# A change to a kernel

A Trainium2 kernel in Tile for eight cores. Each change is traced through the code before it is run; then its result is given, and at the end why.

## The inputs

From the reference program:

~~~python
kernel_name = 'mk_macaron_d1_jaxref_r8_a60bdd'
~~~

The reference program's inputs, by name, type and shape, before any split over the cores:

~~~text
L0_attn_x: bfloat16 [1, 2048, 128]
L0_attn_wq: bfloat16 [128, 128]
L0_attn_w_down: bfloat16 [128, 64]
L0_attn_wk_up: bfloat16 [64, 128]
L0_attn_wv_up: bfloat16 [64, 128]
L0_attn_wo: bfloat16 [128, 128]
L0_ffn_in_proj_w: bfloat16 [384, 128]
L0_ffn_in_proj_b: bfloat16 [384]
L0_ffn_out_proj_w: bfloat16 [128, 128]
L0_ffn_out_proj_b: bfloat16 [128]
L0_ffn_ln1_g: bfloat16 [128]
L0_ffn_ln1_b: bfloat16 [128]
L0_ffn_ln2_g: bfloat16 [128]
L0_ffn_ln2_b: bfloat16 [128]
L0_ffn_wg: bfloat16 [128, 8]
L0_ffn_w1: bfloat16 [8, 128, 512]
L0_ffn_b1: bfloat16 [8, 512]
L0_ffn_w2: bfloat16 [8, 512, 128]
L0_ffn_b2: bfloat16 [8, 128]
~~~

## The kernel

This version passes the check below.

~~~python
import numpy as np
import ml_dtypes
import concourse.bass as bass
from concourse import mybir
from contextlib import ExitStack
BF = mybir.dt.bfloat16
F32 = mybir.dt.float32
U32 = mybir.dt.uint32
ALU = mybir.AluOpType
AF = mybir.ActivationFunctionType
ALL = [list(range(8))]
CORES = ("core_a", "core_b", "hbm")
SCALE = float(1.0 / np.sqrt(np.float32(8.0)))
def input_shard_spec():
    return {
        "L0_ffn_w1": (CORES, None, None),
        "L0_ffn_w2": (CORES, None, None),
        "L0_ffn_b1": (CORES, None),
        "L0_ffn_b2": (CORES, None),
    }
def _shared_table():
    p = np.arange(128)
    ident = np.eye(128)
    center = np.eye(128) - 1.0 / 128
    both = []
    for j in (p % 4, p // 2 % 4):
        both.append(((j[:, None] == j[None]) & (p[:, None] < p[None])).astype(float))
        both.append((j[:, None] == np.arange(4)[None]).astype(float))
    perm = np.zeros((128, 128))
    perm[p, p // 8 * 8 + p % 4 * 2 + p // 4 % 2] = 1
    head = (p[:, None] // 8 % 8 == np.arange(8)[None]).astype(float)
    iota = np.tile(np.arange(8.0), (128, 1))
    return np.concatenate([ident, center, both[0], both[2], perm, both[1], both[3], head, iota], 1).astype(np.float32)
def _core_table():
    p = np.arange(128)
    inv = 1.0 / 10000.0 ** (np.arange(0, 8, 2, dtype=np.float32) / 8)
    freq = inv[(p % 8) // 2]
    out = np.zeros((8, 128, 896), np.float32)
    for c in range(8):
        for a in range(2):
            tok = ((4 * a + p % 4) * 256 + 32 * c + p // 4).astype(np.float32)
            ang = (tok[None] * freq[:, None]).astype(np.float32)
            out[c, :, a * 256 : a * 256 + 128] = np.cos(ang)
            out[c, :, a * 256 + 128 : a * 256 + 256] = np.sin(ang)
        out[c, 0, 512:640] = np.where(p // 16 > c, -30000.0, 0.0)
        out[c, 64, 512:640] = out[c, 0, 512:640]
        for f, jj in enumerate((p % 4, p // 2 % 4)):
            for r in range(8):
                for j in range(4):
                    out[c, r * 4 + j, 640 + 128 * f : 768 + 128 * f] = (j < jj) | ((j == jj) & (r < c))
    return out
def kernel(tc, ins, outs):
    nc = tc.nc
    I = {k.replace("L0_ffn_", "").replace("L0_attn_", "a_"): v for k, v in ins.items()}
    out = outs[0]
    bf = ml_dtypes.bfloat16
    shared_d = nc.inline_tensor(_shared_table().astype(bf), name="shared_tab")
    core_d = nc.inline_tensor(_core_table().astype(bf), name="core_tab")
    E = mybir.EngineType
    with ExitStack() as es:
        es.enter_context(tc.manual_schedule(engines={E.PE, E.Activation, E.DVE, E.Pool}))
        wp = es.enter_context(tc.sbuf_pool(name="wp", bufs=1))
        sp = es.enter_context(tc.sbuf_pool(name="sp", bufs=2))
        pp = es.enter_context(tc.sbuf_pool(name="pp", bufs=10))
        psS = es.enter_context(tc.psum_pool(name="psS", bufs=3))
        psA = es.enter_context(tc.psum_pool(name="psA", bufs=1))
        psM = es.enter_context(tc.psum_pool(name="psM", bufs=1))
        def W(shape, dt=BF, name=None):
            return wp.tile(shape, dt, name=name)
        def M(dt=F32, wide=True):
            n = 512 if dt == F32 else 1024
            if wide:
                return psS.tile([128, 2 * n], dt, name="S", tag="S")
            return psM.tile([128, n], dt, name="m", tag="m")
        sh = W([128, 664], BF, "sh")
        nc.scalar.dma_start(out=sh[:], in_=shared_d[:, :])
        ident, center, perm = sh[:, 0:128], sh[:, 128:256], sh[:, 512:640]
        before = sh[:, 256:384], sh[:, 384:512]
        page = sh[:, 640:644], sh[:, 644:648]
        head, iota = sh[:, 648:656], sh[:, 656:664]
        wv_s, ow_s = W([128, 128], BF, "wv_s"), W([128, 128], BF, "ow_s")
        nc.scalar.dma_start(out=ow_s[:], in_=I["out_proj_w"][:, :])
        nc.scalar.dma_start(out=wv_s[:], in_=I["in_proj_w"][256:384, :])
        w1_s, w2_s = W([128, 512], BF, "w1_s"), W([128, 4, 128], BF, "w2_s")
        nc.scalar.preload_act_table_set("natural_log_exp_and_others")
        pid = nc.sync.partition_id()
        xv = I["a_x"][0].rearrange("(a j r i) d -> r a i j d", a=2, r=8, i=32)
        x_in = []
        for a in range(2):
            t = W([128, 128], BF, f"x{a}")
            nc.sync.dma_start(out=t[:], in_=xv[bass.ds(pid, 1), a])
            x_in.append(t)
        nc.sync.dma_start(out=w1_s[:], in_=I["w1"][0])
        nc.sync.dma_start(out=w2_s[:], in_=I["w2"][0].rearrange("(f p) k -> p f k", p=128))
        ct = W([128, 896], BF, "ct")
        nc.sync.dma_start(out=ct[:], in_=core_d[bass.ds(pid, 1)].rearrange("o p f -> (o p) f"))
        maskK, prior = ct[:, 512:640], (ct[:, 640:768], ct[:, 768:896])
        rowsO, rowsG, rowsB = (W([128, 128], BF, "rows" + n) for n in "OGB")
        for t in (rowsO, rowsG, rowsB):
            nc.vector.memset(t[:], 0.0)
        nc.gpsimd.dma_start(out=rowsO[0:1, :], in_=I["in_proj_b"][256:384].unsqueeze(0))
        nc.gpsimd.dma_start(out=rowsO[1:2, :], in_=I["out_proj_b"][:].unsqueeze(0))
        nc.gpsimd.dma_start(out=rowsG[0:1, :], in_=I["ln1_g"][:].unsqueeze(0))
        nc.gpsimd.dma_start(out=rowsG[1:2, :], in_=I["ln1_b"][:].unsqueeze(0))
        nc.gpsimd.dma_start(out=rowsB[0:4, :], in_=I["b1"][0].rearrange("(f p) -> f p", p=128))
        nc.gpsimd.dma_start(out=rowsB[4:5, :], in_=I["b2"][:, :])
        nc.gpsimd.dma_start(out=rowsB[5:6, :], in_=I["ln2_g"][:].unsqueeze(0))
        nc.gpsimd.dma_start(out=rowsB[6:7, :], in_=I["ln2_b"][:].unsqueeze(0))
        eps = W([128, 1], F32, "eps")
        nc.vector.memset(eps[:], 1e-5)
        mhalf = W([128, 1], F32, "mhalf")
        nc.vector.memset(mhalf[:], -0.5)
        warm_s = W([128, 512], BF, "warm_s")
        nc.vector.memset(warm_s[:], 0.0)
        ones = W([128, 128], BF, "ones")
        nc.vector.memset(ones[:], 1.0)
        onesH = W([128, 4, 32], BF, "onesH")
        nc.vector.memset(onesH[:], 0.0)
        for hh in range(4):
            nc.vector.memset(onesH[:, hh, 8 * hh : 8 * hh + 8], 1.0)
        wg_s = W([128, 8], BF, "wg_s")
        nc.sync.dma_start(out=wg_s[:], in_=I["wg"][:, :])
        wq_s, wd_s = W([128, 128], BF, "wq_s"), W([128, 64], BF, "wd_s")
        wkv_s, wo_s = W([64, 2, 128], BF, "wkv_s"), W([128, 128], BF, "wo_s")
        nc.sync.dma_start(out=wd_s[:], in_=I["a_w_down"][:, :])
        nc.sync.dma_start(out=wkv_s[:, 0, :], in_=I["a_wk_up"][:, :])
        nc.sync.dma_start(out=wkv_s[:, 1, :], in_=I["a_wv_up"][:, :])
        nc.sync.dma_start(out=wq_s[:], in_=I["a_wq"][:, :])
        nc.sync.dma_start(out=wo_s[:], in_=I["a_wo"][:, :])
        W12all = W([128, 8, 128], BF, "W12all")
        b12all = W([128, 128], BF, "b12all")
        Call = [[W([128, 8], BF, f"C{f}{a}") for a in range(2)] for f in range(2)]
        Kall = [W([128, 8, 128], BF, f"K{a}") for a in range(2)]
        Vall = [W([128, 8, 128], BF, f"V{a}") for a in range(2)]
        Fall = [W([64, 8, 2, 128], BF, f"F{a}") for a in range(2)]
        nc.gpsimd.memset(b12all[:].bitcast(F32), 0.0)
        for f in range(2):
            for a in range(2):
                nc.vector.memset(Call[f][a][:], 0.0)
        ohT = [[W([128, 128], BF, f"ohT{f}{a}") for a in range(2)] for f in range(2)]
        for f in range(2):
            for a in range(2):
                nc.gpsimd.memset(ohT[f][a][:].bitcast(F32), 0.0)
        shared_outs = [W12all, b12all, *Call[0], *Call[1], *Kall, *Vall, *Fall]
        cc = es.enter_context(
            tc.collective(replica_groups=ALL, shared_outs=[t[:] for t in shared_outs], sems=12)
        )
        sem_of = {id(t): cc.sems[n] for n, t in enumerate(shared_outs)}
        def gather(dst, src, pattern, to=None, **kw):
            s = sem_of[id(dst)]
            inc = 0
            for t, f in zip(to or [dst[:]], src if isinstance(src, list) else [src]):
                inc += cc.remote_dma_broadcast_einops(t, f, remote_sem=s, repeat=pattern, **kw)
            cc.wait_inc(s, inc, acquire=[dst[:]])
        Qf = [W([128, 2, 4, 128], BF, f"Qf{a}") for a in range(2)]
        Vp = [W([128, 8, 4, 4, 32], BF, f"Vp{a}") for a in range(2)]
        for n in range(3):
            nc.vector.memset(Vp[0][:, 2 * n : 2 * n + 2], 0.0)
        nc.gpsimd.memset(Vp[1][:].rearrange("p x g h c -> p (x g h c)").bitcast(F32), 0.0)
        ident32 = W([128, 128], F32, "ident32")
        nc.vector.tensor_copy(ident32[:], ident)
        center32 = W([128, 128], F32, "center32")
        nc.vector.tensor_copy(center32[:], center)
        perm32 = W([128, 128], F32, "perm32")
        nc.gpsimd.tensor_copy(perm32[:], perm)
        head32 = W([128, 8], F32, "head32")
        nc.gpsimd.tensor_copy(head32[:], head)
        iota32 = W([128, 8], U32, "iota32")
        nc.vector.tensor_copy(iota32[:], iota)
        owT = W([128, 128], BF, "owT")
        M1 = W([128, 128], F32, "M1")
        cols = W([128, 2], F32, "cols")
        biasbc = W([128, 128], F32, "biasbc")
        g1c, b1c = cols[:, 0:1], cols[:, 1:2]
        def row(rows, n):
            return ident[:, n : n + 1].to_broadcast([128, 128]), rows[:]
        wg32 = W([128, 8], F32, "wg32")
        w12, b12 = W([128, 128], BF, "w12"), W([1, 128], BF, "b12")
        rep = W([128, 4, 128], F32, "rep")
        g1b, b1b, g2h, b2h = (rep[:, n, :] for n in range(4))
        wqk = W([128, 4, 128], BF, "wqk")
        wvv = W([128, 128], BF, "wvv")
        def fold():
            owT_p = M(BF)
            nc.tensor.transpose(owT_p[:, 0:128], ow_s[:], ident)
            nc.vector.tensor_copy(owT[:], owT_p[:, 0:128])
            wf_p = M()
            nc.tensor.matmul(wf_p[:, 0:128], wv_s[:], owT[:], start=True, stop=True)
            G = W([128, 128], F32, "G")
            nc.vector.tensor_tensor(G[:], wf_p[:, 0:128], ident32[:], op=ALU.add)
            nc.vector.memset(Vp[0][:, 6:8], 0.0)
            yield
            M1_p = M()
            nc.tensor.matmul(M1_p[:, 0:128], center32[:], G[:], start=True, stop=True)
            nc.vector.tensor_copy(M1[:], M1_p[:, 0:128])
            yield
            rowsO_p = M(BF)
            nc.tensor.transpose(rowsO_p[:, 0:128], rowsO[:], ident)
            bvb = W([128, 1], BF, "bvb")
            nc.scalar.copy(bvb[:], rowsO_p[:, 0:1])
            bias_p = M()
            nc.tensor.matmul(bias_p[:, 0:128], bvb[:].to_broadcast([128, 128]), owT[:], start=True, stop=False)
            nc.tensor.matmul(bias_p[:, 0:128], *row(rowsO, 1), start=False, stop=True)
            nc.scalar.copy(biasbc[:], bias_p[:, 0:128])
            yield
        def setup():
            w1T_p = M(BF)
            for f in range(4):
                nc.tensor.transpose(w1T_p[:, f * 128 : f * 128 + 128], w1_s[:, f * 128 : f * 128 + 128], ident)
            w1T = W([128, 512], BF, "w1T")
            nc.scalar.copy(w1T[:], w1T_p[:, 0:512])
            yield
            w12_p = M()
            for f in range(4):
                nc.tensor.matmul(w12_p[:, 0:128], w1T[:, f * 128 : f * 128 + 128], w2_s[:, f, :], start=f == 0, stop=f == 3)
            nc.scalar.copy(w12[:], w12_p[:, 0:128])
            gather(W12all, w12[:], "R p f -> S p R f")
            rowsG_p = M(BF)
            nc.tensor.transpose(rowsG_p[:, 0:128], rowsG[:], ident)
            nc.scalar.copy(cols[:], rowsG_p[:, 0:2])
            nc.scalar.copy(wg32[:], wg_s[:])
            yield
            colB_p = M(BF)
            nc.tensor.transpose(colB_p[:, 0:128], rowsB[:], ident)
            colsb = W([128, 4], BF, "colsb")
            nc.scalar.copy(colsb[:], colB_p[:, 0:4])
            rep_p = M()
            for n, src in enumerate((row(rowsG, 0), row(rowsG, 1), row(rowsB, 5), row(rowsB, 6))):
                nc.tensor.matmul(rep_p[:, n * 128 : n * 128 + 128], *src, start=True, stop=True)
            b12_p = M()
            for f in range(4):
                nc.tensor.matmul(b12_p[0:1, 0:128], colsb[:, f : f + 1], w2_s[:, f, :], start=f == 0, stop=False)
            nc.tensor.matmul(b12_p[0:1, 0:128], ident[:, 4:5], rowsB[:], start=False, stop=True)
            yield
            nc.scalar.copy(b12[:], b12_p[0:1, 0:128])
            gather(b12all, b12[:], "R p f -> S (R p) f", to=[b12all[0:8]])
            nc.scalar.copy(rep[:, 0:2, :].rearrange("p a b -> p (a b)"), rep_p[:, 0:256])
            nc.scalar.mul(rep[:, 2:4, :].rearrange("p a b -> p (a b)"), rep_p[:, 256:512], 0.5)
            yield
            wdT_p = M(BF)
            nc.tensor.transpose(wdT_p[0:64, 0:128], wd_s[:], ident)
            wdT = W([64, 128], BF, "wdT")
            nc.scalar.copy(wdT[:], wdT_p[0:64, 0:128])
            wkv_p = M()
            nc.tensor.matmul(wkv_p[:, 0:256], wdT[:], wkv_s[:].rearrange("p a b -> p (a b)"), start=True, stop=True)
            nc.scalar.copy(wvv[:], wkv_p[:, 128:256])
            nc.scalar.copy(wqk[:, 0, :], wkv_p[:, 0:128])
            nc.scalar.copy(wqk[:, 2, :], wq_s[:])
            yield
            for w in (0, 2):
                pair = lambda n: wqk[:, n, :].rearrange("p (m two) -> p m two", two=2)
                nc.scalar.mul(pair(w + 1)[:, :, 0], pair(w)[:, :, 1], -1.0)
                nc.scalar.copy(pair(w + 1)[:, :, 1], pair(w)[:, :, 0])
            yield
        def moments(src, nm):
            s6 = sp.tile([128, 6], F32, name="s6")
            nc.vector.bn_stats(s6[:], src)
            mv = sp.tile([128, 2], F32, name="mv" + nm)
            nc.vector.bn_aggr(mv[:], s6[:])
            return mv
        def rsqrt(mv, nm, pool):
            r = sp.tile([128, 1], F32, name="r" + nm)
            if pool:
                nc.gpsimd.tensor_tensor(r[:], mv[:, 1:2], eps[:], op=ALU.add)
                nc.gpsimd.tensor_tensor(r[:], r[:], mhalf[:], op=ALU.pow)
            else:
                nc.scalar.activation(r[:], mv[:, 1:2], AF.Ln, bias=eps[:])
                nc.scalar.activation(r[:], r[:], AF.Exp, scale=-0.5)
            return r[:]
        def ffn(f, a, xin, idn, dst, shadow, pool):
            def m(dt=F32):
                return M(dt, wide=not shadow)
            def rstd(mv, nm, bit):
                return rsqrt(mv, nm, pool & bit)
            def copy(o, i):
                if shadow and f:
                    nc.vector.tensor_copy(o, i)
                else:
                    nc.scalar.copy(o, i)
            xT_p = m(BF if idn is ident else F32)
            nc.tensor.transpose(xT_p[:, 0:128], xin, idn)
            xT = sp.tile([128, 128], F32, name="xT")
            copy(xT[:], xT_p[:, 0:128])
            mv0 = moments(xin, "0")
            yield
            r0 = rstd(mv0, "0", 1)
            yield
            z = m()
            nc.tensor.matmul(z[:, 0:128], xT[:], M1[:], start=True, stop=True)
            yield
            u = sp.tile([128, 128], F32, name="u")
            nc.vector.scalar_tensor_tensor(u[:], z[:, 0:128], r0, biasbc[:], op0=ALU.mult, op1=ALU.add)
            mv1 = moments(u[:], "1")
            m1 = mv1[:, 0:1]
            yield
            r1 = rstd(mv1, "1", 1)
            yield
            n1 = sp.tile([128, 128], F32, name="n1")
            nc.vector.tensor_scalar(n1[:], u[:], m1, r1, op0=ALU.subtract, op1=ALU.mult)
            yield
            nT_p = m()
            nc.tensor.transpose(nT_p[:, 0:128], n1[:], ident32[:])
            yield
            yT = sp.tile([128, 128], F32, name="yT")
            nc.vector.tensor_scalar(yT[:], nT_p[:, 0:128], g1c, b1c, op0=ALU.mult, op1=ALU.add)
            yield
            lg = m()
            nc.tensor.matmul(lg[:, 0:8], yT[:], wg32[:], start=True, stop=True)
            yTb = sp.tile([128, 128], BF, name="yTb")
            (nc.vector.tensor_copy if shadow else nc.scalar.copy)(yTb[:], yT[:])
            yield
            wideP = not shadow
            def experts(h, P):
                nc.tensor.matmul(P, yTb[:], W12all[:, 4 * h : 4 * h + 4, :].rearrange("p e k -> p (e k)"), start=True, stop=True)
            if wideP:
                P = [psS.tile([128, 8, 128], F32, name="S", tag="S") for h in range(2)]
                for h in range(2):
                    experts(h, P[h][:, 0:4, :].rearrange("p e k -> p (e k)"))
                yield
            mx = sp.tile([128, 8], F32, name="mx")
            nc.vector.max(mx[:], lg[:, 0:8])
            ix = sp.tile([128, 8], U32, name="ix")
            nc.vector.max_index(ix[:], mx[:], lg[:, 0:8])
            oh = sp.tile([128, 8], BF, name="oh")
            nc.vector.tensor_tensor(oh[:], iota32[:], ix[:, 0:1].to_broadcast([128, 8]), op=ALU.is_equal)
            nmx = sp.tile([128, 1], F32, name="nmx")
            nc.vector.tensor_scalar(nmx[:], mx[:, 0:1], -1.0, None, op0=ALU.mult)
            lgs = lg[:, 0:8]
            if shadow:
                lgs = sp.tile([128, 8], F32, name="lgs")
                nc.vector.tensor_copy(lgs[:], lg[:, 0:8])
                lgs = lgs[:]
            if not shadow:
                oh32 = sp.tile([128, 8], F32, name="oh32")
                nc.vector.tensor_tensor(oh32[:], iota32[:], ix[:, 0:1].to_broadcast([128, 8]), op=ALU.is_equal)
            yield
            ex = sp.tile([128, 8], F32, name="ex")
            es_ = sp.tile([128, 1], F32, name="es_")
            nc.scalar.activation(ex[:], lgs, AF.Exp, bias=nmx[:], accum_out=es_[:])
            cnt = M(wide=False)
            nc.tensor.matmul(cnt[0:4, 0:8], page[f], oh[:], start=True, stop=True)
            cs = sp.tile([4, 8], BF, name="cs")
            nc.vector.tensor_copy(cs[:], cnt[0:4, 0:8])
            gather(Call[f][a], cs[:], "R p f -> S (R p) f", to=[Call[f][a][0:32]])
            ohT_p = M(wide=False)
            nc.tensor.matmul(ohT_p[0:8, 0:128], oh[:], ident, start=True, stop=True)
            yield
            (nc.vector.tensor_copy if shadow else nc.scalar.copy)(ohT[f][a][0:8, :], ohT_p[0:8, 0:128])
            y1 = sp.tile([128, 128], F32, name="y1")
            nc.gpsimd.tensor_tensor(y1[:], n1[:], g1b, op=ALU.mult)
            nc.gpsimd.tensor_tensor(y1[:], y1[:], b1b, op=ALU.add)
            xb = sp.tile([128, 128], F32, name="xb")
            nc.gpsimd.tensor_tensor(xb[:], xin, b2h, op=ALU.add)
            gate = sp.tile([128, 1], F32, name="gate")
            nc.vector.reciprocal(gate[:], es_[:])
            yield
            pm = [sp.tile([128, 4, 128], BF, name=f"pm{h}") for h in range(2)]
            def chosen(h, P):
                nc.vector.tensor_tensor(
                    pm[h][:], P, oh[:, 4 * h : 4 * h + 4].unsqueeze(2).to_broadcast([128, 4, 128]), op=ALU.mult
                )
            if not shadow:
                for e in range(4):
                    nc.scalar.mul(pm[1][:, e, :], P[1][:, e, :], oh32[:, 4 + e : 5 + e])
                chosen(0, P[0][:, 0:4, :])
                yield
            else:
                for h in range(2):
                    P = m()
                    experts(h, P[:, 0:512])
                    yield
                    chosen(h, P[:, 0:512].rearrange("p (e k) -> p e k", e=4))
                    yield
            osel_p = m()
            for e in range(8):
                nc.tensor.matmul(osel_p[:, 0:128], ident, pm[e // 4][:, e % 4, :], start=e == 0, stop=False)
            nc.tensor.matmul(osel_p[:, 0:128], ohT[f][a][:], b12all[:], start=False, stop=True)
            yield
            if shadow:
                osel = sp.tile([128, 128], F32, name="osel")
                nc.vector.tensor_copy(osel[:], osel_p[:, 0:128])
                osel = osel[:]
            else:
                osel = osel_p[:, 0:128]
            yield
            loc = M(wide=False)
            nc.tensor.matmul(loc[:, 0:8], before[f], oh[:], start=True, stop=False)
            if a == 1:
                nc.tensor.matmul(loc[:, 0:8], ones[:], Call[f][0][:], start=False, stop=False)
            nc.tensor.matmul(loc[:, 0:8], prior[f], Call[f][a][:], start=False, stop=True)
            yield
            kj = sp.tile([128, 8], F32, name="kj")
            keep = sp.tile([128, 1], F32, name="keep")
            nc.vector.scalar_tensor_tensor(kj[:], loc[:, 0:8], 256.0, oh[:], op0=ALU.is_lt, op1=ALU.mult, accum_out=keep[:])
            gk = sp.tile([128, 1], F32, name="gk")
            nc.vector.tensor_tensor(gk[:], keep[:], gate[:], op=ALU.mult)
            u2 = sp.tile([128, 128], F32, name="u2")
            nc.vector.scalar_tensor_tensor(u2[:], osel, gk[:], y1[:], op0=ALU.mult, op1=ALU.add)
            mv2 = moments(u2[:], "2")
            m2 = mv2[:, 0:1]
            yield
            r2 = rstd(mv2, "2", 2)
            t = sp.tile([128, 128], F32, name="t")
            nc.vector.scalar_tensor_tensor(t[:], u2[:], m2, g2h, op0=ALU.subtract, op1=ALU.mult)
            yield
            nc.vector.scalar_tensor_tensor(dst, t[:], r2, xb[:], op0=ALU.mult, op1=ALU.add)
            yield
        x1 = [W([128, 128], F32, f"x1{a}") for a in range(2)]
        x2 = [W([128, 128], F32, f"x2{a}") for a in range(2)]
        y3 = [W([128, 128], BF, f"y3{a}") for a in range(2)]
        def qkv(a, shadow):
            def m(dt=F32):
                return M(dt, wide=not shadow)
            mv3 = moments(x1[a][:], "3")
            m3 = mv3[:, 0:1]
            yield
            r3 = rsqrt(mv3, "3", shadow)
            yield
            xn = sp.tile([128, 128], BF, name="xn")
            nc.vector.tensor_scalar(xn[:], x1[a][:], m3, r3, op0=ALU.subtract, op1=ALU.mult)
            yield
            xT_p = m(BF)
            nc.tensor.transpose(xT_p[:, 0:128], xn[:], ident)
            yield
            xnT = sp.tile([128, 128], BF, name="xnT")
            nc.vector.tensor_copy(xnT[:], xT_p[:, 0:128])
            yield
            k_p, q_p = m(), None if shadow else m()
            if shadow:
                q_p = k_p[:, 256:512]
            for w in range(4):
                dst = k_p[:, w * 128 : w * 128 + 128] if w < 2 else q_p[:, w * 128 - 256 : w * 128 - 128]
                nc.tensor.matmul(dst, wqk[:, w, :], xnT[:], start=True, stop=True)
            v_p = None
            if not shadow:
                v_p = m()
                nc.tensor.matmul(v_p[:, 0:128], xnT[:], wvv[:], start=True, stop=True)
            yield
            cs_ = ct[:, a * 256 : a * 256 + 256]
            abk = sp.tile([128, 256], F32, name="abk")
            nc.vector.tensor_tensor(abk[:], k_p[:, 0:256], cs_, op=ALU.mult)
            kx = sp.tile([128, 128], BF, name="kx")
            nc.vector.tensor_tensor(kx[:], abk[:, 0:128], abk[:, 128:256], op=ALU.add)
            gather(Kall[a], kx[:], "R p t -> S p R t")
            abq = sp.tile([128, 256], F32, name="abq")
            nc.vector.tensor_tensor(abq[:], q_p[:, 0:256], cs_, op=ALU.mult)
            qx = sp.tile([128, 4, 32], BF, name="qx")
            perm = lambda ap: ap.rearrange("p (i j) -> p j i", j=4)
            nc.vector.tensor_tensor(qx[:], perm(abq[:, 0:128]), perm(abq[:, 128:256]), op=ALU.add)
            yield
            if shadow:
                v_p = m()
                nc.tensor.matmul(v_p[:, 0:128], xnT[:], wvv[:], start=True, stop=True)
                yield
            v = sp.tile([128, 128], BF, name="v")
            if shadow:
                nc.vector.tensor_copy(v[:], v_p[:, 0:128])
            else:
                nc.scalar.copy(v[:], v_p[:, 0:128])
            gather(Vall[a], v[:], "R (i jh) f -> S (R i) jh f", sizes={"jh": 8, "i": 16})
            for gl in range(2):
                if gl and not shadow:
                    for hh in range(4):
                        nc.scalar.mul(Qf[a][:, 1, hh, :], qx[:].rearrange("p j i -> p (j i)"), head32[:, 4 + hh : 5 + hh])
                    continue
                nc.vector.tensor_tensor(
                    Qf[a][:, gl, :, :],
                    qx[:].rearrange("p j i -> p (j i)").unsqueeze(1).to_broadcast([128, 4, 128]),
                    head[:, 4 * gl : 4 * gl + 4].unsqueeze(2).to_broadcast([128, 4, 128]),
                    op=ALU.mult,
                )
            yield
            flat = Vp[a][:].rearrange("p x g h c -> p (x g) (h c)")
            vsrc = Vall[a][:].rearrange("p x (g c) -> p (x g) c", g=4)
            for hh in range(4):
                nc.vector.tensor_copy(flat[:, :, 40 * hh : 40 * hh + 8], vsrc[:, :, 8 * hh : 8 * hh + 8])
            yield
        def attend(a, fill):
            acc = psA.tile([128, 4, 128], F32, name="acc", tag="acc")
            blocks = [(b, j, h) for b in range(a + 1) for j in range(4) for h in range(2)]
            units = []
            two = []
            for blk in blocks:
                b, j, h = blk
                nj = 4 - j if b == a else 4
                if nj >= 3:
                    units.append(([(blk, 0), (blk, 2)], nj * 128, 1, []))
                    units.append(([(blk, 1), (blk, 3)], nj * 128, 1, [blk]))
                    if len(units) == 4:
                        units[1], units[2] = units[2], units[1]
                elif nj == 2:
                    units.append(([(blk, g) for g in (0, 1, 2, 3)], 256, 2, [blk]))
                else:
                    two.append(blk)
                    if len(two) == 2:
                        units.append(([(bk, g) for g in range(4) for bk in two], 128, 4, list(two)))
            where = {}
            started = []
            def qk(unit, boost):
                pieces, n, per, _ = unit
                S = psS.tile([128, 2, 512], F32, name="S", tag="S")
                if boost:
                    nc.tensor.matmul(S[:, 0, :], ones[:], warm_s[:], start=True, stop=True)
                half = len(pieces) // 2
                for step in range(2):
                    for q0 in range(half):
                        for q in (q0, q0 + half):
                            blk, g = pieces[q]
                            b, j, h = blk
                            diag = b == a
                            if step and not diag:
                                continue
                            rows = slice(0, 64) if g < 2 else slice(64, 128)
                            dst = S[:, q // per, (q % per) * n : (q % per) * n + n]
                            if step == 0:
                                nc.tensor.matmul(
                                    dst,
                                    Kall[b][rows].rearrange("p r (i x) -> p (r i) x", x=8)[:, :, 4 * h + j],
                                    Qf[a][rows, g % 2, :, 32 * (j if diag else 0) : 128],
                                    start=q % per == 0,
                                    stop=not diag,
                                    skip_group_check=True,
                                )
                            else:
                                nc.tensor.matmul(
                                    dst.rearrange("p (h c) -> p h c", h=4)[:, :, 0:32],
                                    maskK[rows],
                                    ones[rows].rearrange("p (h c) -> p h c", h=4),
                                    start=False,
                                    stop=True,
                                    skip_group_check=True,
                                )
                P = pp.tile([128, 2, 512], BF, name="P")
                nc.scalar.activation(P[:, :, 0 : per * n], S[:, :, 0 : per * n], AF.Exp, scale=SCALE)
                for q, (blk, g) in enumerate(pieces):
                    where[(blk, g)] = P[:, q // per, (q % per) * n : (q % per) * n + n]
            def pv(blk):
                b, j, h = blk
                j0 = j if b == a else 0
                for which in range(2):
                    for hh in range(4):
                        for g in range(4):
                            src = where[(blk, g)].rearrange("p (h c) -> p h c", h=4)[:, hh, :]
                            lhsT = Vp[b][:, 4 * h + j, g, hh, :] if which == 0 else onesH[:, hh, :]
                            nc.tensor.matmul(
                                acc[32 * g : 32 * g + 32, which, 32 * j0 : 128],
                                lhsT,
                                src,
                                start=not started and which == 0 and hh == 0,
                                stop=blk == blocks[-1] and which == 1 and hh == 3,
                                skip_group_check=True,
                            )
                started.append(blk)
            lag = 3
            for n in range(len(units) + lag):
                if n < len(units):
                    qk(units[n], a == 0)
                    fill()
                if n >= lag:
                    for blk in units[n - lag][3]:
                        pv(blk)
                fill()
            R = sp.tile([128, 128], F32, name="R")
            nc.vector.reciprocal(R[:], acc[:, 1, :])
            On = sp.tile([128, 128], BF, name="On")
            nc.vector.tensor_tensor(
                On[:].rearrange("p (i j two) -> p j i two", j=4, two=2),
                acc[:, 0, :].rearrange("p (j i two) -> p j i two", j=4, two=2),
                R[:].rearrange("p (j i two) -> p j i two", j=4, two=2),
                op=ALU.mult,
            )
            at_p = M(wide=False)
            nc.tensor.matmul(at_p[:, 0:128], perm32[:], x1[a][:], start=True, stop=False)
            nc.tensor.matmul(at_p[:, 0:128], On[:], wo_s[:], start=False, stop=True)
            nc.vector.tensor_copy(x2[a][:], at_p[:, 0:128])
        def finish(a):
            gather(Fall[a], y3[a][:], "R (ij two) f -> S ij R two f", sizes={"two": 2})
            ov = out[0].rearrange("(a j r i two) d -> a i j r (two d)", a=2, r=8, i=16, two=2)
            nc.sync.dma_start(out=ov[a], in_=Fall[a][:].rearrange("p r two d -> p r (two d)"))
        def run(gen):
            for _ in gen:
                pass
        def chain(*gens):
            for g in gens:
                yield from g
        def zipped(g0, g1, lead):
            n = 0
            for _ in g0:
                n += 1
                if n > lead:
                    next(g1, None)
        scratch = []
        def warm(n, cols=512):
            if not scratch:
                scratch.append(psA.tile([128, 4, 128], F32, name="acc", tag="acc"))
            for _ in range(n):
                nc.tensor.matmul(
                    scratch[0][:].rearrange("p a b -> p (a b)")[:, 0:cols], ones[:], warm_s[:, 0:cols], start=True, stop=True
                )
        first = chain(ffn(0, 0, x_in[0][:], ident, x1[0][:], False, 0), qkv(0, False))
        second = chain(ffn(0, 1, x_in[1][:], ident, x1[1][:], True, 2), qkv(1, True))
        prep = chain(fold(), setup())
        def go(order):
            for ch in order:
                if ch.isdigit():
                    warm(int(ch))
                else:
                    next({"a": first, "b": second, "s": prep}[ch], None)
        go("6s2a1s1a1sa1sba1asbaa1saasaaaaaba1abasbasb2a1a2a1a1a4aaa")
        assert next(prep, None) is None
        run(first)
        scratch.clear()
        attend(0, lambda: next(second, None))
        run(second)
        third = ffn(1, 0, x2[0][:], ident32[:], y3[0][:], True, 3)
        attend(1, lambda: next(third, None))
        run(third)
        finish(0)
        run(ffn(1, 1, x2[1][:], ident32[:], y3[1][:], False, 0))
        finish(1)
~~~

## The check

Each version is built for the chip and then run in the instruction-level simulator with its race detector on. The run must end, and the outputs must be finite and agree with the reference within bounds. A version can fail by a data race, a semaphore race, a deadlock, NaN or inf, wrong values, a read of memory that it has not written, or a refusal by the build. The simulator fills memory that was never written with NaN and refuses most reads of bytes that still belong to an earlier tile. Tile gives a tile its slot at its first write; tiles of one tag take their slots in the order in which the code first writes them, while other ready work may be reordered; a deadlock over slots is found when the kernel is built.

## Change 1, to the kernel above

~~~diff
--- before.py
+++ after.py
@@ -475,11 +475,9 @@
             for hh in range(4):
                 nc.vector.tensor_copy(flat[:, :, 40 * hh : 40 * hh + 8], vsrc[:, :, 8 * hh : 8 * hh + 8])
             yield
-        def attend(a, fill):
-            acc = psA.tile([128, 4, 128], F32, name="acc", tag="acc")
+        def plan(a):
             blocks = [(b, j, h) for b in range(a + 1) for j in range(4) for h in range(2)]
-            units = []
-            two = []
+            units, two = [], []
             for blk in blocks:
                 b, j, h = blk
                 nj = 4 - j if b == a else 4
@@ -494,14 +492,19 @@
                     two.append(blk)
                     if len(two) == 2:
                         units.append(([(bk, g) for g in range(4) for bk in two], 128, 4, list(two)))
-            where = {}
-            started = []
-            def qk(unit, boost):
-                pieces, n, per, _ = unit
+            return blocks, units
+        def attend(tiles, fill, ended, boost):
+            work = []
+            for a in tiles:
+                blocks, units = plan(a)
+                work += [(a, n, blocks, u) for n, u in enumerate(units)]
+            where, accs = {}, {}
+            def qk(a, n, unit):
+                pieces, cols, per, _ = unit
                 S = psS.tile([128, 2, 512], F32, name="S", tag="S")
-                if boost:
+                half = len(pieces) // 2
+                if boost(a, n):
                     nc.tensor.matmul(S[:, 0, :], ones[:], warm_s[:], start=True, stop=True)
-                half = len(pieces) // 2
                 for step in range(2):
                     for q0 in range(half):
                         for q in (q0, q0 + half):
@@ -511,7 +514,7 @@
                             if step and not diag:
                                 continue
                             rows = slice(0, 64) if g < 2 else slice(64, 128)
-                            dst = S[:, q // per, (q % per) * n : (q % per) * n + n]
+                            dst = S[:, q // per, (q % per) * cols : (q % per) * cols + cols]
                             if step == 0:
                                 nc.tensor.matmul(
                                     dst,
@@ -531,48 +534,57 @@
                                     skip_group_check=True,
                                 )
                 P = pp.tile([128, 2, 512], BF, name="P")
-                nc.scalar.activation(P[:, :, 0 : per * n], S[:, :, 0 : per * n], AF.Exp, scale=SCALE)
+                nc.scalar.activation(P[:, :, 0 : per * cols], S[:, :, 0 : per * cols], AF.Exp, scale=SCALE)
                 for q, (blk, g) in enumerate(pieces):
-                    where[(blk, g)] = P[:, q // per, (q % per) * n : (q % per) * n + n]
-            def pv(blk):
+                    where[(a, blk, g)] = P[:, q // per, (q % per) * cols : (q % per) * cols + cols]
+            def pv(a, blk, blocks):
                 b, j, h = blk
+                first = a not in accs
+                if first:
+                    accs[a] = psA.tile([128, 4, 128], F32, name="acc", tag="acc")
                 j0 = j if b == a else 0
                 for which in range(2):
                     for hh in range(4):
                         for g in range(4):
-                            src = where[(blk, g)].rearrange("p (h c) -> p h c", h=4)[:, hh, :]
+                            src = where[(a, blk, g)].rearrange("p (h c) -> p h c", h=4)[:, hh, :]
                             lhsT = Vp[b][:, 4 * h + j, g, hh, :] if which == 0 else onesH[:, hh, :]
                             nc.tensor.matmul(
-                                acc[32 * g : 32 * g + 32, which, 32 * j0 : 128],
+                                accs[a][32 * g : 32 * g + 32, which, 32 * j0 : 128],
                                 lhsT,
                                 src,
-                                start=not started and which == 0 and hh == 0,
+                                start=first and which == 0 and hh == 0,
                                 stop=blk == blocks[-1] and which == 1 and hh == 3,
                                 skip_group_check=True,
                             )
-                started.append(blk)
+                if blk == blocks[-1]:
+                    ended(a, accs[a])
             lag = 3
-            for n in range(len(units) + lag):
-                if n < len(units):
-                    qk(units[n], a == 0)
-                    fill()
-                if n >= lag:
-                    for blk in units[n - lag][3]:
-                        pv(blk)
-                fill()
+            for m in range(len(work) + lag):
+                if m < len(work):
+                    a, n, blocks, unit = work[m]
+                    qk(a, n, unit)
+                if m >= lag:
+                    a, n, blocks, unit = work[m - lag]
+                    for blk in unit[3]:
+                        pv(a, blk, blocks)
+                fill(m)
+        def normalized(a, acc):
+            On = sp.tile([128, 128], BF, name="On")
             R = sp.tile([128, 128], F32, name="R")
             nc.vector.reciprocal(R[:], acc[:, 1, :])
-            On = sp.tile([128, 128], BF, name="On")
             nc.vector.tensor_tensor(
                 On[:].rearrange("p (i j two) -> p j i two", j=4, two=2),
                 acc[:, 0, :].rearrange("p (j i two) -> p j i two", j=4, two=2),
                 R[:].rearrange("p (j i two) -> p j i two", j=4, two=2),
                 op=ALU.mult,
             )
+            return On
+        def residual(a, On):
             at_p = M(wide=False)
             nc.tensor.matmul(at_p[:, 0:128], perm32[:], x1[a][:], start=True, stop=False)
             nc.tensor.matmul(at_p[:, 0:128], On[:], wo_s[:], start=False, stop=True)
             nc.vector.tensor_copy(x2[a][:], at_p[:, 0:128])
+            yield
         def finish(a):
             gather(Fall[a], y3[a][:], "R (ij two) f -> S ij R two f", sizes={"two": 2})
             ov = out[0].rearrange("(a j r i two) d -> a i j r (two d)", a=2, r=8, i=16, two=2)
@@ -598,7 +610,7 @@
                     scratch[0][:].rearrange("p a b -> p (a b)")[:, 0:cols], ones[:], warm_s[:, 0:cols], start=True, stop=True
                 )
         first = chain(ffn(0, 0, x_in[0][:], ident, x1[0][:], False, 0), qkv(0, False))
-        second = chain(ffn(0, 1, x_in[1][:], ident, x1[1][:], True, 2), qkv(1, True))
+        second = chain(ffn(0, 1, x_in[1][:], ident, x1[1][:], False, 0), qkv(1, False))
         prep = chain(fold(), setup())
         def go(order):
             for ch in order:
@@ -606,15 +618,20 @@
                     warm(int(ch))
                 else:
                     next({"a": first, "b": second, "s": prep}[ch], None)
-        go("6s2a1s1a1sa1sba1asbaa1saasaaaaaba1abasbasb2a1a2a1a1a4aaa")
+        go("6s2a1s1a1sab1sbabasbabsababababababsababsbabsababababababababababab")
         assert next(prep, None) is None
         run(first)
+        run(second)
         scratch.clear()
-        attend(0, lambda: next(second, None))
-        run(second)
-        third = ffn(1, 0, x2[0][:], ident32[:], y3[0][:], True, 3)
-        attend(1, lambda: next(third, None))
-        run(third)
+        On = {}
+        third = []
+        def ended(a, acc):
+            On[a] = normalized(a, acc)
+            if a == 0:
+                third.append(chain(residual(0, On[0]), ffn(1, 0, x2[0][:], ident32[:], y3[0][:], True, 3)))
+        attend((0, 1), lambda m: third and next(third[0], None), ended, lambda a, n: a == 0)
+        run(residual(1, On[1]))
+        run(third[0])
         finish(0)
         run(ffn(1, 1, x2[1][:], ident32[:], y3[1][:], False, 0))
         finish(1)
~~~

### Trace

1. The diff, hunk by hunk.
 - `plan(a)` takes over the building of `blocks` and `units`.
 - `attend(tiles, ...)` runs both tiles through one `work` list. `n` in slices becomes `cols`, and `where` is keyed by `(a, blk, g)`.
 - `acc` (psA, one slot) is now created in `pv` at the first block of each tile, and `ended` is called at the last block.
 - `normalized` and `residual` are split out. `residual` uses psM tag `m`, one slot.
 - `second` becomes `ffn(0, 1, ..., False, 0)` and `qkv(1, False)`, so its `m()` tiles move from psM to psS tag `S`.
 - The `go` string is replaced, `run(second)` moves ahead of attention, and `third` is filled from inside `attend`.

2. PSUM space. An `S` tile is `2 * 512` fp32, which is 4 KiB or two banks. Three slots take six banks, and psA and psM take one each, giving eight. No pool size changes.

3. Plan and lag. For a=0 the units are 4 (j=0), 4 (j=1), 2 (j=2) and 1 (j=3), 11 in all. For a=1 they are 16 + 11 = 27. So `work` has 38 entries and m runs from 0 to 40. P tiles have 10 slots. A piece made at m is consumed at about m+3, or m+5 around the swapped units, so about six are live at once. Closed by `bufs=10`.

4. Does the second `acc` overwrite the first before it is read? `pv(0, last)` runs at m=13 and calls `ended(0, accs[0])`, which emits `nc.vector.reciprocal(R[:], acc[:, 1, :])` and the product. The first write of `accs[1]` comes at the next `pv`, for a=1, so the slot's readers are already emitted and depend on nothing later. `start` is set on `which == 0 and hh == 0` for each of four quadrants. On the Trainium skill's page PSUM that clears the whole bank for the quadrants written, so the later `which == 1` matmuls overwrite first and then add. Closed.

5. Can `run(residual(1, On[1]))` take psM while `third` holds it? Fills run from m=13 to m=40, 28 calls. `third` has 1 yield from `residual` and 22 from the shadow `ffn`, 23 in all. It is finished before `at_p` for tile 1 is written. Closed by that count.

6. Does `prep` finish within `go`? The string holds nine `s`. `fold` yields three times and `setup` six times. All work segments are run.

7. Slots of tag `S` under the new interleaving. Segments of the wide `ffn`:
 - F7 `nT_p`, F8 `yT`, F9 `lg`, F10 both `P` tiles;
 - F11 `mx`/`ix`/`oh`/`oh32` on VectorE;
 - F12 `ex`, `cnt`, `cs`, `ohT_p`;
 - F13 the `ohT` copy on ScalarE;
 - F14 the readers of both `P` tiles.

 Before the sixth `s`, `a` has run F1–F6 and `b` F1–F5. That `s` writes `colB_p`, `rep_p` and `b12_p`. The last two are read only in the seventh `s`.

8. Between the sixth and seventh `s` the letters alternate: aF7, bF6, aF8, bF7, aF9, bF8, aF10, bF9, aF11, bF10, aF12, bF11. The S tiles are then written in the order nT(a), nT(b), lg(a), P0(a), P1(a), lg(b), P0(b), P1(b).

9. Do `rep_p` and `b12_p` already block this? `colB_p` is released by `nc.scalar.copy(colsb...)`. If any freed slot may be taken, nT(a), nT(b) and lg(a) pass through that one slot in turn, each released by the `yT` of its own stream. ScalarE then runs `yTb` of a, `yTb` of b and `ex` of a, none needing a later S tile, and reaches the copies of `b12_p` and `rep_p`. Those free two slots. Under that allocation the step does not block. Under strict rotation nT(b) would need `rep_p`, whose copy lies behind `yTb` of b on ScalarE, and it would already be a cycle.

10. The next need is P0(b). The live tiles are P0(a), P1(a) and lg(b), all three slots. Each release in turn:
 - lg(b) needs `nc.vector.max(mx[:], lg[:, 0:8])` of b (bF11). In code order on VectorE that follows aF12's `nc.vector.tensor_copy(cs[:], cnt[0:4, 0:8])`.
 - `cs` of a needs `nc.tensor.matmul(cnt[0:4, 0:8], page[f], oh[:], ...)` of a. In code order on TensorE that follows bF10, the matmuls into P0(b) and P1(b).
 - P0(a) needs `chosen(0, P[0][:, 0:4, :])` in aF14 on VectorE, also behind `cs` of a.
 - P1(a) needs the `nc.scalar.mul(pm[1]...)` calls in aF14. They lie behind aF13's copy of `ohT_p` on ScalarE, and that matmul is likewise behind P0(b) on TensorE.

 So TensorE at P0(b) waits for one of three releases, and each waits for a TensorE instruction queued after P0(b).

11. Could the queues be reordered to escape? `cnt` belongs to tag `m`, so the first-write order within tag `S` does not hold it. If ready work could pass P0(b), `cnt`, `cs` and then `max` of b would proceed and the cycle would vanish. However, `tc.manual_schedule(engines={E.PE, E.Activation, E.DVE, E.Pool})` names exactly TensorE, ScalarE, VectorE and Pool. The `go` string, with its counted `warm` matmuls, suggests that those engines keep the written order. That call's definition is not printed; its name and use point to program order. The Trainium skill (TensorE: Matmul & The Clock Gate) also says that matmuls start and complete in program order, so the chip will not move `cnt` ahead.

12. Was the same shape present before? In the earlier version `second` was shadowed: its `m()` came from psM, and it held no wide `P` pair. Between the sixth and seventh `s` only two `a` segments ran, with one S tile, `lg`. lg, P0 and P1 of a single stream fit in three slots exactly. The new version asks the same three slots for two such streams.

13. Weighing. Attention, accumulators, P slots and psM close by count. The order of tag `S` with two wide streams does not: at P0(b) of bF10 all three slots are held, and every release lies behind P0(b) in program order. If the manual order holds, this is certain and is met at the build. The remaining doubt is whether the builder may move `cnt` ahead. The forecast is a deadlock over slots.

Verdict before the run: it deadlocks (chance of passing: 33 in 100).

### Result

The version deadlocked.

~~~text
concourse.bass_interp.DeadlockException: Deadlock detected!
Tile S_378 (needed by I-380, InstMatmult from kernel.py::314) is waiting for a slot of tag 'S' (without tag= or offset=, a tile's tag is its name) of pool 'psS' (bufs=3); all of that tag's slots are held by S_360, S_361, S_364.
If the tiles on a line above must be live at the same time, raise bufs= for their tag or give some of them another tag.
Core 0, ins I-381, InstMatmult from kernel.py::314 deadlocked waiting for instruction I-380, InstMatmult from kernel.py::314 to start in instruction I-381
Core 0, ins I-386, InstMatmult from kernel.py::341 deadlocked waiting for instruction I-381, InstMatmult from kernel.py::314 to start in instruction I-386
Core 0, ins I-388, InstTensorCopy from kernel.py::343 deadlocked waiting for instruction I-386, InstMatmult from kernel.py::341 to complete in instruction I-388
Core 0, ins I-389, InstRemoteDMABroadcastHostgenTriggerAnt from kernel.py::153 deadlocked waiting for instruction I-388, InstTensorCopy from kernel.py::343 to complete in instruction I-389
Core 0, ins I-390, InstRemoteWaitInc from kernel.py::154 deadlocked waiting for instruction I-389, InstRemoteDMABroadcastHostgenTriggerAnt from kernel.py::153 to complete in instruction I-390
Core 0, ins I-392, InstMatmult from kernel.py::346 deadlocked waiting for instruction I-386, InstMatmult from kernel.py::341 to start in instruction I-392
Core 0, ins I-394, InstMax from kernel.py::321 deadlocked waiting for instruction I-388, InstTensorCopy from kernel.py::343 to start in instruction I-394
Core 0, ins I-396, InstMaxIndex from kernel.py::323 deadlocked waiting for instruction I-394, InstMax from kernel.py::321 to complete in instruction I-396
Core 0, ins I-398, InstTensorTensor from kernel.py::325 deadlocked waiting for instruction I-396, InstMaxIndex from kernel.py::323 to complete in instruction I-398
Core 0, ins I-400, InstTensorScalarPtr from kernel.py::327 deadlocked 
~~~

## Trying a fix

Step 10 found this fault. `S_378`, needed by I-380 at kernel.py::314, is P0(b); S_360, S_361 and S_364 are P0(a), P1(a) and lg(b). I-386, I-388 and I-394 are its `cnt`, `cs` and `max` links. The repair must order tag `S` writes in `go`.

~~~diff
--- before.py
+++ after.py
@@ -619,5 +619,5 @@
                 else:
                     next({"a": first, "b": second, "s": prep}[ch], None)
-        go("6s2a1s1a1sab1sbabasbabsababababababsababsbabsababababababababababab")
+        go("6s2a1s1a1sab1sbabasbabsabsabbaaaasaabbbbsbabbaaabababababababababaababbabbb")
         assert next(prep, None) is None
         run(first)
~~~

Both streams stay wide and interleaved. At every write of tag `S`, at most two older tiles still have readers later in the code; each expert pair starts with only its own `lg` live, each `qkv` triple with none. Tag `m` never overlaps, and all nine `s` precede their users. The risks are a miscounted segment and a fault in the merged `attend` that the deadlock hid; its slots close by count, so a pass is likely. Chance of passing: 84 in 100.

The patched version passed the check.

The patched version passed, though it was not run on a chip. Only the `go` string changed, so the result confirms the slot order as the cause and lets the merged `attend` through. The patch cures the fault: both streams stay wide. It gives up the close alternation, since the expert segments of `second` now follow those of `first`. The repair did not have to lie in `go`: each `P` tile uses only its first bank, so putting both halves of a stream into the two banks of one tile would be another place to mend, which was not run.

## Why change 1 failed

The rule comes from the message and from `bufs=3`: a first write takes a free slot of its tag, and where none is free, at least one holder's release must not wait for that write or for an instruction queued behind it in the fixed engine order. Before the change one wide stream alone used tag `S` for its `lg` and expert pair, while `second` drew from `psM`, so the three slots were enough.

On a chip. The build stops while the instructions are being ordered, so no program exists and nothing reaches a chip.

The trace in hindsight. Step 10 decided it, and the message bears out its chain; that the readers of `P[0]` and `P[1]` of `first` lie behind P0(b) too follows from the code. One detail of step 9 is false: lg(a) is not released by `yT` but by its own readers, `max`, `max_index` and `ex` of `first`. None of these needs a later S tile, so the conclusion of that step stands. Step 11 rested on left-out lines, since the definition of `tc.manual_schedule` is not printed; the message settles it, because I-386 waits for I-381 to start. Step 9 left the slot policy open; the holders show that `rep_p` and `b12_p` had given up their slots, so strict rotation was not in force. The failing run did not reach the attention of steps 3 to 5. The patched version keeps that code and passes, and the counts hold: 11 and 27 units, 38 entries, 28 fills against 23 yields.

To carry over. When two software streams that share a pool tag are interleaved under a fixed engine order, list the tiles of that tag live at each first write, and where they fill its slots, check that some holder's release does not itself wait, through data or through its engine's order, for the instruction that needs the slot.
